# A change to a kernel

A Trainium2 kernel in raw Bass. Each change is traced through the code before it is run; then its result is given, and at the end why.

## The inputs

The reference program's inputs, by name, type and shape:

~~~text
x: float32 [3125, 128]
src: int32 [100000]
dst: int32 [100000]
edge_attr_64: float32 [100000, 64]
edge_type_16: int32 [100000]
L0_gnn_We1: float32 [320, 32]
L0_gnn_be1: float32 [32]
L0_gnn_We2: float32 [32, 128]
L0_gnn_be2: float32 [128]
L0_gnn_Wn1: float32 [256, 64]
L0_gnn_bn1: float32 [64]
L0_gnn_Wn2: float32 [64, 128]
L0_gnn_bn2: float32 [128]
L1_gnn_W: float32 [128, 128]
L1_gnn_a_src: float32 [4, 32]
L1_gnn_a_tgt: float32 [4, 32]
L2_gnn_W: float32 [128, 128]
L2_gnn_a_left: float32 [16, 8]
L2_gnn_a_right: float32 [16, 8]
L2_gnn_bias: float32 [128]
L3_gnn_bases: float32 [8, 128, 128]
L3_gnn_coefficients: float32 [16, 8]
L3_gnn_w_self: float32 [128, 128]
~~~

## The kernel

This version passes the check below. Parts that the changes do not touch are left out, as marked.

~~~python
import math
from contextlib import ExitStack
from itertools import chain
import concourse.bass as bass
from concourse import mybir
ALU = mybir.AluOpType
ACT = mybir.ActivationFunctionType
AX = mybir.AxisListType
F32 = mybir.dt.float32
I32 = mybir.dt.int32
BF16 = mybir.dt.bfloat16
SP, DVE, ACTE = mybir.EngineType.SP, mybir.EngineType.DVE, mybir.EngineType.Activation
F16 = mybir.dt.float16
P = 128
N_NODES = 3125
N_BINS = -(-N_NODES // P)
N_ROWS = N_BINS * P
FULL = N_NODES // P
LAST = N_NODES - FULL * P
D = 128
N_EDGES = 100000
SORT_P = 125
SORT_J = N_EDGES // SORT_P
TILES = 4
BLOCK = TILES * P
HALF_TILES = TILES // 2
HALF = HALF_TILES * P
N_HALVES = (N_EDGES + N_BINS * (HALF - 1)) // HALF
UNROLL = 16
GROUP = 8
WIDE = 2 * GROUP
N_BLOCKS = -(-N_HALVES // (2 * UNROLL)) * UNROLL
N_HALVES = 2 * N_BLOCKS
N_POS = N_BLOCKS * BLOCK
EDGE_D = 64
N_REL, N_BASES = 16, 8
HID1, HID2 = 32, 64
IN_D = EDGE_D + HID1
EPS = 1e-5
BIG = 1e30
DW = 4
# ... lines 42 to 46 left out
CHUNK = 5
# ... lines 48 to 56 left out
    for _ in extra:
# ... lines 58 to 76 left out
class Chain:
    def __init__(self, eng, sem):
        self.eng, self.sem, self.n = eng, sem, 0
    def do(self, ins):
        self.n += 1
        ins.then_inc(self.sem, 1)
        self.eng.wait_ge(self.sem, self.n)
class Core:
# ... lines 85 to 95 left out
    def ps(self, name, shape=(P, 512)):
        return self.ctx.enter_context(self.nc.psum_tensor(f"{self.tag}_ps_{name}", list(shape), F32))
# ... lines 98 to 104 left out
def constants(nc, g):
    with Core(nc, "con") as c:
# ... lines 107 to 109 left out
        def _(gp):
            ch = Chain(gp, s_c)
            ch.do(gp.memset(g.ident[:], 0.0))
            ch.do(gp.affine_select(out=g.ident[:], in_=g.ident[:], compare_op=ALU.not_equal, fill=1.0,
                                   base=0, pattern=[[-1, P]], channel_multiplier=1))
            ch.do(gp.memset(g.ones[:], 1.0))
            ch.do(gp.affine_select(out=g.earlier[:], in_=g.ones[:], compare_op=ALU.is_gt, fill=0.0,
                                   base=0, pattern=[[1, P]], channel_multiplier=-1))
# ... lines 118 to 149 left out
def bin_counts(v, sort, s_count, n):
    for a in range(N_BINS):
        if a >= len(sort.in_bin):
            v.wait_ge(s_count, n + a + 1 - len(sort.in_bin))
        v.tensor_scalar(sort.in_bin[a % len(sort.in_bin)], sort.bin_f[:], float(a), 0.0, ALU.is_equal, ALU.add,
                        accum_out=sort.counts[:, a:a + 1]).then_inc(s_count, 1)
        yield
def block_tables(v, ch, g, sort, turn, bins_i, bins_f, starts):
    s_row, s_col, s_past, s_tab = turn
    total = sort.p_total[:, 0:N_BINS]
    yield ch.do(v.tensor_single_scalar(sort.upto[:], total, float(HALF - 1), ALU.add))
    yield ch.do(v.tensor_copy(sort.blocks_i[:], sort.upto[:]))
    yield ch.do(v.tensor_single_scalar(sort.blocks_i[:], sort.blocks_i[:], HALF.bit_length() - 1,
                                       ALU.logical_shift_right))
    yield ch.do(v.tensor_copy(sort.blocks[:], sort.blocks_i[:]))
# ... lines 165 to 175 stand in the diff
    v.tensor_copy(sort.cols[:, 0:1], sort.p_total[0:N_BINS, P:P + 1])
    ch.do(v.tensor_copy(sort.cols[:, 1:2], sort.p_total[0:N_BINS, 2 * P:2 * P + 1]))
    blocks = g.iota_blocks[0:N_BINS, 0:N_HALVES]
    yield v.tensor_scalar(sort.past[:, 0, :], blocks, sort.cols[:, 0:1], None, ALU.is_ge)
    yield ch.do(v.tensor_scalar(sort.past[:, 1, :], blocks, sort.cols[:, 0:1], sort.cols[:, 1:2], ALU.is_ge, ALU.mult))
    v.sem_inc(s_past, 1)
    yield
    yield
    v.wait_ge(s_tab, 1)
    yield ch.do(v.tensor_single_scalar(bins_f[:], sort.p_pos[:, 0:N_HALVES], float(N_BINS - 1), ALU.min))
    yield v.tensor_copy(bins_i[:], bins_f[0:1, :])
    yield v.scalar_tensor_tensor(starts[:], g.iota_blocks[:, 0:N_HALVES], float(HALF), sort.p_tab[:, 0:N_HALVES],
                                 ALU.mult, ALU.add)
    yield ch.do(v.tensor_scalar(sort.none[:], sort.p_pos[:, 0:N_HALVES], float(N_BINS), float(N_POS),
                                ALU.is_ge, ALU.mult))
    yield ch.do(v.tensor_tensor(starts[:], starts[:], sort.none[:], ALU.add))
def table_turns(pe, g, sort, turn):
    s_row, s_col, s_past, s_tab = turn
    pe.wait_ge(s_row, 1)
    pe.transpose(sort.p_total[0:N_BINS, P:2 * P], sort.upto[:], g.ident[:])
    pe.transpose(sort.p_total[0:N_BINS, 2 * P:3 * P], sort.step[:], g.ident[:]).then_inc(s_col, 1)
def table_sums(pe, g, sort, turn):
    s_row, s_col, s_past, s_tab = turn
# ... lines 199 to 202 left out
def source_words(v, g, s_ord, s_res, s_src):
    def done(n):
        v.wait_ge(s_ord, n)
    v.tensor_tensor(g.X[:], g.X[:], g.H[:], ALU.add).then_inc(s_res, 1)
# ... lines 207 to 212 left out
    for bit in range(1, LEVELS):
        ins = v.tensor_single_scalar(p_i[:, bit:bit + 1], p_i[:, 0:1], bit, ALU.logical_shift_right)
    ins.then_inc(s_ord, 1)
# ... lines 216 to 223 left out
    v.tensor_scalar(g.sign[:, 0:LEVELS], g.sign[:, 0:LEVELS], -2.0, 1.0, ALU.mult, ALU.add).then_inc(s_ord, 1)
    done(6)
    v.tensor_single_scalar(g.less_sign[:], g.sign[:], -1.0, ALU.mult)
    v.tensor_tensor(g.turn_sign[:], g.sign[:, 0:LEVELS], g.sign[:, 1:LEVELS + 1], ALU.mult).then_inc(s_ord, 1)
    for _ in range(SRC_AT - 4):
# ... lines 229 to 236 left out
    v.scalar_tensor_tensor(dst_i, dst_i, float(N_REL), mixed_f, ALU.mult, ALU.add).then_inc(s_ord, 1)
# ... lines 238 to 240 left out
    v.tensor_single_scalar(real, src_i, float(P), ALU.add).then_inc(s_ord, 1)
# ... lines 242 to 255 left out
    counted.bin_f, counted.counts = mixed.bitcast(BF16)[:, 0:SORT_J], g.counts
# ... lines 257 to 267 left out
def relation_weights(v, g, s_in, s_wall):
    v.wait_ge(s_in, 32)
    per_base = g.coef[:].rearrange("p (r b) -> p r b", b=N_BASES)
    wide, n = [D, 4, D], 0
    for r in range(0, N_REL, 4):
        wall = g.wall[:, r:r + 4, :]
        for b in range(N_BASES):
            ge(v, s_wall, n)
            v.tensor_tensor(g.part[:] if b else wall, g.bases[:, b, :].unsqueeze(1).broadcast_to(wide),
                            per_base[:, r:r + 4, b:b + 1].broadcast_to(wide), ALU.mult).then_inc(s_wall, 1)
            n += 1
            yield
            if b:
                v.wait_ge(s_wall, n)
                v.tensor_tensor(wall, wall, g.part[:], ALU.add).then_inc(s_wall, 1)
                n += 1
                yield
def sort_rows(v, ch, here, there, width):
    size = 2
    while size <= width:
# ... lines 288 to 292 left out
        here, there = there, here
        step = half // 2
        while step:
# ... lines 296 to 298 left out
            here, there = there, here
# ... lines 300 to 313 left out
def ordered_rows(v, g, s_ord, n):
    here, there = g.words_in[:].bitcast(F32), g.words[:].bitcast(F32)
    size = 2
    while size <= WORDS:
        step = size // 2
        while step:
# ... lines 320 to 322 left out
            here, there, step = there, here, step // 2
# ... lines 324 to 329 left out
def merged_rows(v, g, s_mrg, s_swap):
    here, there = g.words[:].bitcast(F32), g.words_in[:].bitcast(F32)
# ... lines 332 to 334 left out
    for level in range(1, LEVELS + 1):
        for bit in range(level - 1, -1, -1):
# ... lines 337 to 344 left out
            v.tensor_scalar(turned, other, far, None, ALU.mult).then_inc(s_mrg, 1)
            n += 1
            v.wait_ge(s_mrg, n)
            v.scalar_tensor_tensor(there, here, own, turned, ALU.mult, ALU.min).then_inc(s_mrg, 1)
            n += 1
            here, there = there, here
        yield
        v.wait_ge(s_mrg, n)
        v.tensor_scalar(there, here, g.sign[:, 0:1], None, ALU.mult).then_inc(s_mrg, 1)
        n += 1
        here, there = there, here
        step = WORDS // 2
        while step:
# ... lines 358 to 361 left out
            here, there, step = there, here, step // 2
def swap_rows(sp, g, s_mrg, s_out, s_swap):
    here, there = g.words, g.words_in
    other = g.H[:].rearrange("p a f -> p (a f)")[:, 0:WORDS]
    n = 0
    for level in range(1, LEVELS + 1):
        for bit in range(level - 1, -1, -1):
            ge(sp, s_mrg, n)
            for mine, far in partners(2 ** bit):
                sp.dma_start(other[mine, :], here[far, :].bitcast(F32)).then_inc(s_swap, 16)
            n += 2
            here, there = there, here
        n += 1 + WORDS.bit_length() - 1
        if WORDS.bit_length() % 2:
            here, there = there, here
    sp.wait_ge(s_mrg, n)
    sp.dma_start(g.words_dram.rearrange("(p f) -> p f", p=P), here[:]).then_inc(s_out, 16)
    sp.wait_ge(s_out, 16)
# ... lines 380 to 386 stand in the diff
        ch.do(v.tensor_single_scalar(sort.in_bin[0], sort.bin_f[:], float(a), ALU.is_equal))
        ch.do(v.tensor_tensor_scan(sort.rank[:], sort.in_bin[0], sort.in_bin[0], 0.0, ALU.add, ALU.max))
        ins = v.scalar_tensor_tensor(sort.pick[:, a % PICKS, :], sort.rank[:], sort.base[0:SORT_P, a:a + 1],
                                     sort.in_bin[0], ALU.add, ALU.mult)
        ch.do(ins)
        v.sem_inc(s_pick, 1)
    v.wait_ge(s_pos, N_BINS)
    for n, half in enumerate(HALVES):
        ch.do(v.tensor_copy(pos_i[:, half], sort.p_place[n][0:SORT_P, 0:SORT_J // 2]))
def sum_bins(pe, g, sort, s_pick, s_pos):
    for a in range(N_BINS):
        pe.wait_ge(s_pick, a + 1)
        for n, half in enumerate(HALVES):
            mm = pe.matmul(sort.p_place[n][0:SORT_P, 0:SORT_J // 2], g.ident[0:SORT_P, 0:SORT_P],
                           sort.pick[:, a % PICKS, half], start=(a == 0), stop=(a == N_BINS - 1))
        mm.then_inc(s_pos, 1)
def as_blocks(rec_dram):
    return rec_dram.rearrange("(k p t) w -> p k (t w)", p=P, t=HALF_TILES)
def opening(nc, g, args, edges_dram, rec_d_dram):
    with Core(nc, "ord") as c:
        sort = Shared()
# ... lines 408 to 410 left out
        sort.bin_i = c.sb("bin_i", [SORT_P, SORT_J], I32)
        sort.bin_f, hot = c.sb("bin_f", [SORT_P, SORT_J], BF16), c.sb("hot", [SORT_P, SORT_J])
        sort.in_bin = [c.sb(f"in_bin{n}", [SORT_P, SORT_J], BF16)[:] for n in range(4)]
        sort.rank = c.sb("rank", [SORT_P, SORT_J], F16)
        pos_i = c.sb("pos_i", [SORT_P, SORT_J], I32)
        spare = c.sb("spare", [SORT_K, 12 * BLOCK + 1], I32)[:]
        mixed, tidy = (spare[:, n * BLOCK * DW:(n + 1) * BLOCK * DW].rearrange("p (e w) -> p e w", w=DW) for n in range(2))
        slots_a, slots_b, slot_no, aims = (spare[:, (8 + n) * BLOCK:(9 + n) * BLOCK] for n in range(4))
        row_base = spare[:, 12 * BLOCK:12 * BLOCK + 1].bitcast(F32)
        sort.pick = c.sb("pick", [SORT_P, PICKS, SORT_J])
        sort.counts = c.sb("counts", [SORT_P, N_BINS + 1])
        sort.blocks_i = c.sb("blocks_i", [P, N_BINS], I32)
        sort.blocks, sort.upto, sort.base, sort.step = (
            c.sb(n, [P, N_BINS]) for n in ("blocks", "upto", "base", "step"))
        sort.past, sort.none = c.sb("past", [N_BINS, 2, N_HALVES]), c.sb("none", [P, N_HALVES])
        sort.cols = c.sb("cols", [N_BINS, 2])
        bins_f = c.sb("bins_f", [P, N_HALVES])
        down = c.sb("down", [SORT_P, 1])
        recs = c.sb("recs", [SORT_P, SORT_J, DW], I32)
# ... lines 430 to 438 stand in the diff
                c.sem(n) for n in
                "dst src next z v cnt mm flag recs out emp em done sc id vu w0 upick upos node back aims tidy put "
                "slot mean std rstd h t tc m mc row count".split())
        turn, s_x = c.sems("turn", 4), c.sems("x", N_BINS // CHUNK)
        block = c.block()
        by_edge = "(p j) -> p j"
        chunks = [range(a, min(a + CHUNK, N_BINS)) for a in range(0, N_BINS, CHUNK)]
        groups = [range(a, min(a + 4, N_BINS)) for a in range(0, N_BINS, 4)]
        @block.sync
        def _(sp):
            first, loads = first_weights(g, args), weight_loads(g, args)
            sp.dma_start(dst_i[:], args["dst"].rearrange(by_edge, p=SORT_P)).then_inc(s_dst, 16)
            for bins in chunks:
                last = min(bins[-1] + 1, FULL)
                sp.dma_start(g.X[:, bins[0]:last, :], args["x"][bins[0] * P:last * P, :].rearrange(
                    "(a b) f -> b a f", b=P)).then_inc(s_x[bins[0] // CHUNK], 16)
            sp.wait_ge(s_z, 3)
            sp.dma_start(g.X[0:LAST, FULL, :], args["x"][FULL * P:N_NODES, :]).then_inc(s_x[-1], 16)
            sp.dma_start(next_i[0:SORT_P - 1, :],
                         args["dst"].rearrange(by_edge, p=SORT_P)[1:SORT_P, 0:1],
                         allow_slow_non_contiguous=True).then_inc(s_next, 16)
# ... lines 460 to 468 stand in the diff
                         recs[:].rearrange("p j w -> p (j w)")).then_inc(s_out, 16)
# ... lines 470 to 483 stand in the diff
                    sp.dma_start(mixed, rec_d_dram[blocks, :].rearrange("(k e) w -> k e w", e=BLOCK)
                                 ).then_inc(s_back, 16)
                    sp.wait_ge(s_back, 16 * (3 * n + 1))
                    sp.wait_ge(s_aims, n + 1)
                    sp.dma_start(g.rec_b_dram[blocks, :].rearrange("(k e) w -> k e w", e=BLOCK), tidy
                                 ).then_inc(s_back, 16)
                    sp.dma_start(g.dst_d_dram[blocks].rearrange("(k e) -> k e", e=BLOCK), aims).then_inc(s_back, 16)
                    sp.wait_ge(s_back, 16 * (3 * n + 3))
        @block.scalar
        def _(act):
            act.wait_ge(s_dst, 16)
            act.copy(dst_f, dst_i[:]).then_inc(s_recs, 1)
            for n, bins in enumerate(chunks):
                act.wait_ge(s_x[n], 16 if n + 1 < len(chunks) else 32)
                for a in bins:
                    ins = act.activation(g.H[:, a, :], g.X[:, a, :], ACT.Copy, accum_out=g.mu[:, a:a + 1])
                ins.then_inc(s_mean, 1)
                act.wait_ge(s_mean, 2 * n + 1)
                here = slice(bins[0], bins[-1] + 1)
                act.mul(g.mu[:, here], g.mu[:, here], -1.0 / D).then_inc(s_mean, 1)
                act.wait_ge(s_mean, 2 * n + 2)
                for a in bins:
# ... lines 506 to 537 stand in the diff
            for n, _ in enumerate(bin_counts(v, sort, s_count, 0)):
                if n == N_BINS - 6:
                    v.wait_ge(s_next, 16)
                    ch.do(v.tensor_copy(next_f[:], next_i[:]))
                    v.wait_ge(s_recs, 1)
# ... lines 543 to 558 stand in the diff
            v.tensor_scalar(g.node[:], bins_f[:], float(P), g.iota_p[:], ALU.mult, ALU.add)
# ... lines 560 to 570 stand in the diff
                v.wait_ge(s_slot, 2)
                for n in range(2):
                    v.wait_ge(s_back, 16 * (3 * n + 1))
                    s_u.do(v.tensor_single_scalar(slots_a, mixed[:, :, 1].bitcast(F32), float(4 * BLOCK * N_BINS), ALU.add))
                    s_u.do(v.tensor_single_scalar(slots_a, slots_a, 12, ALU.logical_shift_left))
                    s_u.do(v.tensor_tensor(slots_a, slots_a, slot_no, ALU.bitwise_or))
                    by_node = sort_rows(v, s_u, slots_a.bitcast(F32), slots_b.bitcast(F32), HALF).bitcast(I32)
                    s_u.do(v.tensor_single_scalar(slots_a, by_node, BLOCK - 1, ALU.bitwise_and))
                    s_u.do(v.tensor_scalar(slots_a, slots_a, row_base, float(n * SORT_K * BLOCK), ALU.add, ALU.add))
                    v.sem_inc(s_tidy, 1)
                    v.wait_ge(s_put, 16 * BLOCK * (n + 1))
                    v.tensor_copy(aims, tidy[:, :, 1].bitcast(F32)).then_inc(s_aims, 1)
                    v.wait_ge(s_back, 16 * (3 * n + 3))
        @block.tensor
        def _(pe):
            def turn_nodes(n):
                pe.wait_ge(s_h, n + 1)
                if n >= 2:
                    pe.wait_ge(s_tc, n - 1)
                bins = groups[n]
# ... lines 591 to 619 stand in the diff
            gp.iota(recs[:, :, 2], pattern=[[1, SORT_J]], base=0, channel_multiplier=SORT_J).then_inc(s_id, 1)
            gp.iota(recs[:, :, 3].bitcast(F32), pattern=[[1, SORT_J]], base=0, channel_multiplier=SORT_J,
                    allow_small_or_imprecise_dtypes=True).then_inc(s_id, 1)
            gp.memset(g.rec_d[:], 0).then_inc(s_emp, 1)
            gp.wait_ge(s_emp, 1)
            gp.memset(g.rec_d[:, :, 1:2].bitcast(F32), float(-2 * N_ROWS)).then_inc(s_emp, 1)
            gp.iota(g.words[:], pattern=[[1 << INDEX_BIT, WORDS]], base=0,
                    channel_multiplier=(WORDS // 4) << INDEX_BIT)
            gp.memset(g.acc[:], 0.0)
            gp.wait_ge(s_flag, 1)
            unsorted = gp.value_load(g.unsorted[0:1, 0:1], min_val=0, max_val=1)
            with gp.If(unsorted > 0):
                gp.wait_ge(s_done, 1)
                gp.wait_ge(s_em, 16)
                for j in range(SORT_J):
                    gp.indirect_dma_start(rec_d_dram, bass.IndirectOffsetOnAxis(pos_i[:, j:j + 1], axis=0),
                                          recs[:, j, :], None).then_inc(s_sc, 16)
                gp.iota(slot_no, pattern=[[1, BLOCK]], base=0, channel_multiplier=0).then_inc(s_slot, 1)
# ... lines 638 to 644 left out
def layer_norm(v, ch, g, s_var, s_std):
# ... lines 646 to 653 left out
    v.wait_ge(s_std, 1)
# ... lines 655 to 664 left out
def node_phase(nc, g, layer, tables):
    with Core(nc, f"n{layer}") as c:
        ht = c.sb("ht", [D, N_ROWS])
        wt = c.sb("wt", [D, D])
        p_t = [c.ps(f"t{i}") for i in range(2)]
        p_m = [c.ps(f"m{i}") for i in range(5)]
        s_var, s_std, s_h, s_v = c.sem("var"), c.sem("std"), c.sem("h"), c.sem("v")
        s_t, s_tc, s_w, s_wc, s_m, s_mc, s_tab = (c.sem(n) for n in ("t", "tc", "w", "wc", "m", "mc", "tab"))
        s_row, s_ma = c.sem("row"), c.sem("ma")
        groups = [range(a, min(a + 4, N_BINS)) for a in range(0, N_BINS, 4)]
        if layer in (1, 2):
            heads = 4 if layer == 1 else 8
            f = D // heads
            whole = c.sb("stage", [P, N_BINS, tables.shape[-1]])
            stage = whole[:, :, 0:heads * (f + 1)].rearrange("p a (h f) -> p a h f", h=heads)
        if layer == 3:
            ring = 3
            stage = c.sb("stage", [P, ring, N_REL * D])
# ... lines 683 to 685 left out
            sort.blocks, sort.upto, sort.step = (c.sb(n, [P, N_BINS]) for n in ("blocks", "upto", "step"))
            sort.past, sort.none = c.sb("past", [N_BINS, 2, N_HALVES]), c.sb("none", [P, N_HALVES])
            sort.cols = c.sb("cols", [N_BINS, 2])
            bins_f, first_s = c.sb("bins_f", [P, N_HALVES]), c.sb("first_s", [P, N_HALVES])
            sort.p_before, sort.p_total, sort.p_pos, sort.p_tab = None, c.ps("total"), p_t[0], p_t[1]
            s_cnt, turn = c.sem("cnt"), c.sems("turn", 4)
        block = c.block()
        @block.scalar
        def _(act):
            act.wait_ge(s_var, 1)
            act.activation(g.std[:], g.var[:], ACT.Sqrt).then_inc(s_std, 1)
            for n, bins in enumerate(groups):
                act.wait_ge(s_t, n + 1)
                act.copy(ht[:, bins[0] * P:(bins[-1] + 1) * P],
                         p_t[n % 2][:, 0:len(bins) * P]).then_inc(s_tc, 1)
            if layer in (1, 2):
                for a in range(N_BINS):
                    act.wait_ge(s_m, a + 1)
                    act.copy(stage[:, a, :, 0:f],
                             p_m[a % 4][:, 0:D].rearrange("p (h f) -> p h f", h=heads)).then_inc(s_mc, 1)
            if layer == 3:
                for a in range(N_BINS):
                    for part in (1, 3):
                        n = 5 * a + part
                        act.wait_ge(s_m, n + 1)
                        if part == 1 and a >= ring:
                            act.wait_ge(s_out[a % ring], 16 * (a // ring))
                        act.copy(stage[:, a % ring, (part - 1) * 512:part * 512], p_m[n % 5][:]).then_inc(s_ma, 1)
        @block.tensor
        def _(pe):
            if layer in (2, 3):
                pe.transpose(p_m[3][:, 0:D], (g.w2 if layer == 2 else g.w_self)[:], g.ident[:]).then_inc(s_w, 1)
            pe.wait_ge(s_h, 1)
            for n, bins in enumerate(groups):
                if n >= 2:
                    pe.wait_ge(s_tc, n - 1)
# ... lines 722 to 724 left out
                mm.then_inc(s_t, 1)
# ... lines 726 to 728 left out
            for a in range(N_BINS):
                pe.wait_ge(s_tc, a // 4 + 1)
                lhs = ht[:, a * P:(a + 1) * P]
                def out(parts):
                    nonlocal n_m
                    if layer == 3 and n_m >= 5:
# ... lines 735 to 737 left out
                        else:
                            pe.wait_ge(s_mc, 3 * a_ + part // 2 + 1)
                    if layer != 3 and n_m >= 4:
                        pe.wait_ge(s_mc, n_m - 3)
                    bank = p_m[n_m % (5 if layer == 3 else 4)]
                    for at, w in parts:
                        mm = pe.matmul(bank[:, at:at + w.shape[-1]], lhs, w, start=True, stop=True)
                    mm.then_inc(s_m, 1)
# ... lines 746 to 750 left out
                if layer == 3:
# ... lines 752 to 759 left out
                    if a == SUMS_AT:
                        pe.wait_ge(s_tc, len(groups))
                        table_sums(pe, g, sort, turn)
        @block.vector
        def _(v):
            ch = Chain(v, s_v)
            if layer in (2, 3):
                v.wait_ge(s_w, 1)
                v.tensor_copy(wt[:], p_m[3][:, 0:D]).then_inc(s_wc, 1)
            layer_norm(v, ch, g, s_var, s_std)
            v.sem_inc(s_h, 1)
            if layer == 1:
                v.memset(stage[:, :, :, f], 1.0)
            if layer in (1, 2):
                for side in range(2):
# ... lines 775 to 779 left out
                    for a in range(N_BINS):
                        if side == 0:
                            v.wait_ge(s_mc, a + 1)
                        ins = v.tensor_tensor(prod[:, a], stage[:, a, :, 0:f], a_row, ALU.mult)
# ... lines 784 to 789 left out
            if layer == 3:
                tables_s = source_tables(v, ch, g, sort, turn, bins_f, first_s, s_cnt)
                for a in range(N_BINS):
                    if a:
                        next(tables_s, None)
                    for part in (0, 2, 4):
                        n = 5 * a + part
                        v.wait_ge(s_m, n + 1)
                        if part == 0:
                            v.tensor_tensor(g.X[:, a, :], g.X[:, a, :], p_m[n % 5][:, 0:D],
                                            ALU.add).then_inc(s_mc, 1)
# ... lines 801 to 803 left out
                        v.tensor_copy(stage[:, a % ring, (part - 1) * 512:part * 512],
                                      p_m[n % 5][:]).then_inc(s_mc, 1)
# ... lines 806 to 808 left out
        def _(sp):
            if layer == 3:
                rows = tables.rearrange("(a n r) f -> a n (r f)", a=N_BINS, n=P)
                for a in range(N_BINS):
                    sp.wait_ge(s_mc, 3 * a + 3)
                    sp.wait_ge(s_ma, 2 * a + 2)
                    sp.dma_start(rows[a], stage[:, a % ring, :]).then_inc(s_out[a % ring], 16)
                for n in range(ring):
                    sp.wait_ge(s_out[n], 16 * len(range(n, N_BINS, ring)))
            else:
                sp.wait_ge(s_tab, 1)
                sp.dma_start(tables.rearrange("(a n) f -> n a f", a=N_BINS), whole[:]).then_inc(s_row, 16)
                sp.wait_ge(s_row, 16)
# ... lines 822 to 838 left out
def gather_stages(act, gp, rec, words, index, rows, tables, s_ix, s_g, s_tick, s_free, ring=UNROLL):
    per = 16 * TILES * len(rows)
    def lay(k, q, b):
        ge(act, s_g[b], q * per)
        for n, w in enumerate(words):
            ins = act.copy(index[b][:, n, :], rec[:, bass.ds(k * TILES, TILES), w])
        ins.then_inc(s_ix, 1)
    def gather(k, q, b):
# ... lines 847 to 849 left out
        for n in range(len(rows)):
            for t in range(TILES):
                gp.indirect_dma_start(rows[n][b][:, t, :], None, tables[n],
                                      bass.IndirectOffsetOnAxis(index[b][:, n, t:t + 1], axis=0)).then_inc(s_g[b], 16)
    return lay, gather
def edge_mlp(nc, g, args, edge_attr, edges_dram, rec_d_dram):
    with Core(nc, "mlp") as c:
        hot = [c.sb(f"hot{b}", [P, TILES, P]) for b in range(RING)]
        index = [c.sb(f"index{b}", [P, 2, TILES], I32) for b in range(UNROLL)]
# ... lines 859 to 884 left out
        def _(gp):
# ... lines 886 to 895 left out
        def _(sp):
# ... lines 897 to 900 left out
            def load_run(k, q, b):
# ... lines 902 to 904 left out
                for h, start in halves(k, b):
# ... lines 906 to 911 left out
                    sp.dma_start(row[b][:, tiles, 0:EDGE_D],
                                 edge_attr[bass.ds(start, HALF), :].rearrange("(p t) f -> p t f", p=P)
                                 ).then_inc(s_e[b], 16 * HALF_TILES)
# ... lines 915 to 924 left out
            def load_source(k, q, b):
                if isinstance(k, int) and k == SRC_AT:
                    sp.wait_ge(s_res, 1)
                    for tile, key in zip(g.source, ("src", "dst", "type")):
                        sp.dma_start(tile, args[key].rearrange("(p j) -> p j", p=SORT_P)).then_inc(s_src, 16)
# ... lines 930 to 935 left out
        def _(act):
# ... lines 937 to 941 left out
            def turned(k, q, b):
                act.wait_ge(s_turn, k + 1)
                ge(act, s_h1, k - 1)
                act.copy(row_t[b % 2][:], p_row[0:IN_D, :]).then_inc(s_turned, 1)
# ... lines 946 to 949 left out
            def em_relu(k, q, b):
                act.wait_ge(s_em, k + 1)
                ge(act, s_h2, k - 1)
                act.activation(em[b % 2][:].rearrange("p (h f) -> p h f", h=2), p_em, ACT.Relu,
                               bias=g.be2[:]).then_inc(s_emr, 1)
# ... lines 955 to 960 left out
        def _(pe):
            pe.wait_ge(s_init, 2)
            def turn(k, q, b):
# ... lines 964 to 1029 left out
        def _(v):
# ... lines 1031 to 1037 left out
            def localize(k, q, b):
# ... lines 1039 to 1042 left out
                first, shift = (n[:, bass.ds(2 * k, 2)].unsqueeze(2).broadcast_to(both) for n in (g.first, g.shift))
# ... lines 1044 to 1049 left out
            def make_hot_t(k, q, b):
                v.wait_ge(s_aim[b], 32 * (q + 1))
                ge(v, s_q, k - (RING - 1))
                for h in range(2):
                    ins = aimed(v, g, hot_t[b % RING], aim[b], k, h)
# ... lines 1055 to 1061 left out
            def bring_dst(k, q, b):
                ge(v, s_q, k - (RING - 1))
                tick(v, s_tick)
                for h, a in dst_bins(k, b):
                    ins = v.tensor_copy(dst[b % RING][:, h:h + 1, :], g.dst0[:, bass.ds(a, 1), :])
# ... lines 1067 to 1077 left out
RING = 4
# ... lines 1079 to 1084 left out
def add_sum(nc, v, g, bin_of, p_sum, width, ring, s_sum, s_acc, s_tick):
    bins = halves_of(nc, DVE, bin_of, N_BINS - 1)
    def fn(k, q, b):
        bank = p_sum if ring == 1 else p_sum[b % ring]
# ... lines 1089 to 1096 left out
def finish(nc, g, layer, out=None):
    with Core(nc, f"f{layer}") as c:
# ... lines 1099 to 1101 left out
        def _(v):
            ch = Chain(v, s_v)
            if layer in (1, 2):
# ... lines 1105 to 1111 left out
                for a in range(N_BINS):
                    ins = v.tensor_tensor(tmp[:, a], acc[:, a, :, 0:f],
# ... lines 1114 to 1127 left out
        if out is not None:
            @block.sync
            def _(sp):
# ... lines 1131 to 1134 left out
def relation_sum(nc, g):
    with Core(nc, "rel") as c:
        hot = [c.sb(f"hot{b}", [P, TILES, P]) for b in range(UNROLL)]
        word = [c.sb(f"word{b}", [P, TILES], I32) for b in range(UNROLL)]
        index = [c.sb(f"index{b}", [P, 1, TILES], I32) for b in range(UNROLL)]
# ... lines 1140 to 1149 left out
        def _(sp):
# ... lines 1151 to 1160 left out
        def _(gp):
# ... lines 1162 to 1164 left out
        def _(pe):
# ... lines 1166 to 1175 left out
        def _(v):
# ... lines 1177 to 1195 left out
def softmax_sum(nc, g, args):
    H, f = 4, D // 4
    W = H * (f + 1)
    ROW = W + H
    LANES = GROUP * H
    cells = [P, GROUP, TILES, H]
    with Core(nc, "gat") as c:
        rows = c.sb("row", [P, WIDE, TILES, ROW])
        index = [c.sb(f"index{b}", [P, 1, TILES], I32) for b in range(WIDE)]
# ... lines 1205 to 1217 left out
        p_t, p_iota, p_wgt = c.ps("t"), c.ps("iota"), c.ps("wgt")
# ... lines 1219 to 1236 left out
        def at_end(fn):
            def stage(k, q, b):
# ... lines 1239 to 1242 left out
        def _(gp):
# ... lines 1244 to 1246 left out
        def _(sp):
# ... lines 1248 to 1267 left out
        def _(act):
            lay = gather_stages(act, None, *io, WIDE)[0]
            act.wait_ge(s_init, 4)
            bins = halves_of(nc, ACTE, g.bin_d, N_BINS - 1)
            def bring_tgt(k, q, b):
                ge(act, s_t, k - (WIDE - 1))
                tick(act, s_tick)
                for h, a in bins(k, b):
                    ins = act.copy(tgt[b][:, h:h + 1, :], g.tgt[:, bass.ds(a, 1), 0:H])
                ins.then_inc(s_tgt, 1)
            def bring_local(k, n, b, q):
                ge(act, s_lane, n - 1)
                here = g.rec_d[:, bass.ds((k - (GROUP - 1)) * TILES, GROUP * TILES), 1].bitcast(F32).rearrange(
# ... lines 1281 to 1285 left out
            def to_lanes(k, n, b, q):
                act.wait_ge(s_lane, n + 1)
                ge(act, s_top, n)
                for bank, to in ((p_loc, lane_loc), (p_e, lane_e)):
                    ins = act.copy(in_lane(to), bank[0:LANES, :].rearrange("l (h t p) -> l h t p", h=2, p=P))
# ... lines 1291 to 1309 left out
        def _(pe):
# ... lines 1311 to 1350 left out
        def _(v):
# ... lines 1352 to 1358 left out
            def make_hot_t(k, q, b):
                v.wait_ge(s_aim[b % RING], 32 * (4 * q + b // RING + 1))
                ge(v, s_t, k - (RING - 1))
                for h in range(2):
                    ins = aimed(v, g, hot_t[b % RING], aim[b % RING], k, h)
# ... lines 1364 to 1392 left out
            def subtract(k, n, b, q):
# ... lines 1394 to 1406 left out
            def fades(k, n, b, q):
# ... lines 1408 to 1411 left out
                for h in range(H):
                    ins = v.tensor_tensor_scan(most[:, 1:2 * GROUP + 1, h], keep, mine[:, :, h], most[:, 0:1, h],
# ... lines 1414 to 1445 left out
def attention_sum(nc, g, args):
    heads, f = 8, D // 8
    W, T = heads * (f + 1), heads
    with Core(nc, "att") as c:
        hot = [c.sb(f"hot{b}", [P, TILES, P]) for b in range(UNROLL)]
        index = [c.sb(f"index{b}", [P, 1, TILES], I32) for b in range(UNROLL)]
# ... lines 1452 to 1456 left out
        p_t = [c.ps(f"t{b}") for b in range(2)]
# ... lines 1458 to 1461 left out
        (s_ix, s_init, s_hot, s_turn, s_turned, s_tgt, s_t, s_read, s_val, s_wgt, s_msg, s_sum, s_acc) = (
            c.sem(n) for n in "ix init hot turn turned tgt t read val wgt msg sum acc".split())
# ... lines 1464 to 1557 left out
        g.ident, g.ones, g.earlier = sb("ident", [P, P]), sb("ones", [P, P]), sb("earlier", [P, P])
        g.iota, g.iota_blocks = sb("iota", [P, P]), sb("iota_blocks", [P, N_HALVES])
        g.rec_d = sb("rec_d", [P, N_POS // P, DW], I32)
        g.bin_d, g.bin_s = sb("bin_d", [1, N_HALVES], I32), sb("bin_s", [1, N_HALVES], I32)
        rec_d_dram = dram("rec_d_dram", [N_POS, DW], I32)
# ... lines 1563 to 1570 left out
        g.first, g.shift = sb("first", [P, N_HALVES]), sb("shift", [P, N_HALVES])
        g.wall = sb("wall", [D, N_REL, D])
        edges_dram = dram("edges_dram", [N_EDGES, DW], I32)
        g.X = sb("X", [P, N_BINS, D])
        g.w0 = sb("w0", [D, P])
        g.we1_row = sb("we1_row", [IN_D, HID1])
        g.we2, g.wn1_msg = sb("we2", [IN_D, D]), sb("wn1_msg", [D, 64])
        g.wn2, g.bn2, g.be2, g.bias0 = sb("wn2", [P, D]), sb("bn2", [P, D]), sb("be2", [P, 1]), sb("bias0", [P, P])
# ... lines 1579 to 1581 left out
        g.p_i, g.counts = sb("p_i", [P, LEVELS], I32), sb("counts_s", [SORT_P, N_BINS])
        g.H, g.TMP = sb("H", [P, N_BINS, D]), sb("TMP", [P, N_BINS, D])
        g.mu, g.var, g.std = (sb(n, [P, N_BINS]) for n in ("mu", "var", "std"))
        g.acc = sb("acc", [P, N_BINS, 136])
        g.den, g.tgt = sb("den", [P, N_BINS, 8]), sb("tgt", [P, N_BINS, 8])
        g.dst0 = g.TMP[:, :, 0:IN_D]
        g.tab0, g.tab1, g.tab2 = dram("tab0", [N_ROWS, 32]), dram("tab1", [N_ROWS, 136]), dram("tab2", [N_ROWS, 136])
# ... lines 1589 to 1609 left out
def kernel(**inputs):
# ... lines 1611 to 1616 left out
    for short, name in _INS.items():
        a = _np.ascontiguousarray(inputs[name])
        arrays[f"in_{name}"] = a
        args[short] = nc.dram_tensor(f"in_{name}", a.shape, _mybir.dt.from_np(a.dtype), kind="ExternalInput").ap()
# ... lines 1621 to 1624 left out
~~~

## The check

Each version is built for the chip and then run in the instruction-level simulator with its race detector on. The run must end, and the outputs must be finite and agree with the reference within bounds. A version can fail by a data race, a semaphore race, a deadlock, NaN or inf, wrong values, a read of memory that it has not written, or a refusal by the build. The simulator fills memory that was never written with NaN and refuses most reads of bytes that still belong to an earlier tile.

## Change 1, to the kernel above

~~~diff
--- before.py
+++ after.py
@@ -165,11 +165,6 @@
     yield ch.do(v.tensor_tensor_scan(sort.upto[:], sort.blocks[:], sort.blocks[:], 0.0, ALU.add, ALU.max))
     ch.do(v.scalar_tensor_tensor(sort.step[:], sort.blocks[:], float(-HALF), total, ALU.mult, ALU.add))
     yield v.sem_inc(s_row, 1)
-    if sort.p_before is not None:
-        ch.do(v.tensor_tensor(sort.base[:], sort.upto[:], sort.blocks[:], ALU.subtract))
-        ch.do(v.tensor_scalar(sort.base[:], sort.base[:], float(HALF), -1.0, ALU.mult, ALU.add))
-        ch.do(v.tensor_tensor(sort.base[0:SORT_P, :], sort.base[0:SORT_P, :], sort.p_before[0:SORT_P, 0:N_BINS],
-                              ALU.add))
     yield
     yield
     v.wait_ge(s_col, 1)
@@ -380,7 +375,12 @@
 HALVES = [slice(n * SORT_J // 2, (n + 1) * SORT_J // 2) for n in range(2)]
 PICKS = 2
 SORT_K = N_BLOCKS // 2
-def positions(v, ch, sort, pos_i, s_pick, s_pos):
+def positions(v, ch, sort, pos_i, s_mm, s_pick, s_pos):
+    v.wait_ge(s_mm, 2)
+    ch.do(v.tensor_tensor(sort.base[:], sort.upto[:], sort.blocks[:], ALU.subtract))
+    ch.do(v.tensor_scalar(sort.base[:], sort.base[:], float(HALF), -1.0, ALU.mult, ALU.add))
+    ch.do(v.tensor_tensor(sort.base[0:SORT_P, :], sort.base[0:SORT_P, :], sort.p_before[0:SORT_P, 0:N_BINS],
+                          ALU.add))
     for a in range(N_BINS):
         if a >= PICKS:
             v.wait_ge(s_pos, a - PICKS + 1)
@@ -430,9 +430,10 @@
         dst_f = recs[:, :, 1].bitcast(F32)
         ht, stage = c.sb("ht", [D, N_ROWS]), c.sb("stage", [P, N_BINS, HID1])
         eps = c.sb("eps", [P, 1])
-        sort.p_pos, sort.p_before, sort.p_total, sort.p_tab = (c.ps(n) for n in ("pos", "before", "total", "tab"))
+        sort.p_pos, sort.p_total, sort.p_tab = (c.ps(n) for n in ("pos", "total", "tab"))
         sort.p_place = [sort.p_pos, sort.p_tab]
-        p_t, p_m = [c.ps(f"t{n}") for n in range(2)], [c.ps(f"m{n}") for n in range(2)]
+        p_t, p_m = [c.ps(f"t{n}") for n in range(2)], [c.ps(f"m{n}") for n in range(3)]
+        sort.p_before = p_t[0]
         s_dst, s_src, s_next, s_z, s_v, s_cnt, s_mm, s_flag, s_recs, s_out, s_emp, s_em, s_done, s_sc, s_id, s_vu, \
             s_w0, s_upick, s_upos, s_node, s_back, s_aims, s_tidy, s_put, s_slot, s_mean, s_std, s_rstd, s_h, s_t, \
             s_tc, s_m, s_mc, s_row, s_count = (
@@ -460,9 +461,6 @@
             sp.dma_start(src_i[:], args["src"].rearrange(by_edge, p=SORT_P)).then_inc(s_src, 16)
             for tile, array in first:
                 sp.dma_start(tile, array).then_inc(s_w0, 16)
-            sp.wait_ge(s_emp, 2)
-            sp.dma_start(as_blocks(rec_d_dram), g.rec_d[:].rearrange("p (k t) w -> p k (t w)", t=HALF_TILES)
-                         ).then_inc(s_em, 16)
             sp.wait_ge(s_recs, 2)
             sp.wait_ge(s_id, 2)
             sp.dma_start(edges_dram.rearrange("(p j) w -> p (j w)", p=SORT_P),
@@ -470,14 +468,19 @@
             for tile, array in loads:
                 sp.dma_start(tile, array).then_inc(s_node, 16)
             sp.wait_ge(s_out, 16)
-            sp.wait_ge(s_em, 16)
-            sp.wait_ge(s_mc, len(groups))
-            sp.dma_start(g.tab0.rearrange("(a n) f -> n a f", a=N_BINS), stage[:]).then_inc(s_row, 16)
+            table = g.tab0.rearrange("(a n) f -> n a f", a=N_BINS)
+            for n in (3, len(groups) - 1):
+                bins = slice(0 if n == 3 else 16, groups[n][-1] + 1)
+                sp.wait_ge(s_mc, n + 1)
+                sp.dma_start(table[:, bins, :], stage[:, bins, :]).then_inc(s_row, 16)
             sp.wait_ge(s_node, 16 * len(loads))
-            sp.wait_ge(s_row, 16)
+            sp.wait_ge(s_row, 32)
             sp.wait_ge(s_flag, 1)
             unsorted = sp.value_load(g.unsorted[0:1, 0:1], min_val=0, max_val=1)
             with sp.If(unsorted > 0):
+                sp.wait_ge(s_emp, 2)
+                sp.dma_start(as_blocks(rec_d_dram), g.rec_d[:].rearrange("p (k t) w -> p k (t w)", t=HALF_TILES)
+                             ).then_inc(s_em, 16)
                 sp.wait_ge(s_sc, 16 * SORT_J)
                 for n in range(2):
                     blocks = slice(n * SORT_K * BLOCK, (n + 1) * SORT_K * BLOCK)
@@ -506,32 +509,28 @@
                     ins = act.activation(g.TMP[:, a, :], g.X[:, a, :], ACT.Square, bias=g.mu[:, a:a + 1],
                                          accum_out=g.var[:, a:a + 1])
             ins.then_inc(s_std, 1)
+            act.wait_ge(s_std, 1)
+            act.activation(g.std[:], g.var[:], ACT.Sqrt, scale=1.0 / D, bias=eps[:]).then_inc(s_std, 1)
             act.wait_ge(s_src, 16)
             act.copy(recs[:, :, 0], src_i[:]).then_inc(s_recs, 1)
-            act.wait_ge(s_std, 1)
-            act.activation(g.std[:], g.var[:], ACT.Sqrt, scale=1.0 / D, bias=eps[:]).then_inc(s_std, 1)
             act.wait_ge(s_rstd, 2)
-            for bins in groups:
-                for a in bins:
-                    ins = act.activation(g.H[:, a, :], g.X[:, a, :], ACT.Relu, bias=g.std[:, a:a + 1],
-                                         scale=g.var[:, a:a + 1])
-                ins.then_inc(s_h, 1)
-            for n, bins in enumerate(groups):
-                act.wait_ge(s_t, n + 1)
-                act.copy(ht[:, bins[0] * P:(bins[-1] + 1) * P], p_t[n % 2][:, 0:len(bins) * P]).then_inc(s_tc, 1)
-            for n, bins in enumerate(groups):
-                act.wait_ge(s_m, n + 1)
-                made = p_m[n % 2][:, 0:len(bins) * P].rearrange("p (a f) -> p a f", f=P)
-                here = slice(bins[0], bins[-1] + 1)
-                act.copy(stage[:, here, :], made[:, :, 0:HID1])
-                act.copy(g.dst0[:, here, :], made[:, :, HID1:P]).then_inc(s_mc, 1)
+            for n in range(len(groups) + 1):
+                if n < len(groups):
+                    for a in groups[n]:
+                        ins = act.activation(g.H[:, a, :], g.X[:, a, :], ACT.Relu, bias=g.std[:, a:a + 1],
+                                             scale=g.var[:, a:a + 1])
+                    ins.then_inc(s_h, 1)
+                if n:
+                    bins = groups[n - 1]
+                    act.wait_ge(s_t, n)
+                    act.copy(ht[:, bins[0] * P:(bins[-1] + 1) * P],
+                             p_t[(n - 1) % 2][:, 0:len(bins) * P]).then_inc(s_tc, 1)
         @block.vector
         def _(v):
             ch = Chain(v, s_v)
             v.memset(next_i[:], N_NODES).then_inc(s_z, 1)
             v.memset(g.X[:, FULL, :], 0.0).then_inc(s_z, 1)
             v.memset(eps[:], EPS)
-            v.memset(g.bias0[:, 0:HID1], 0.0)
             v.tensor_copy(g.we1_row[EDGE_D:IN_D, :], g.ident[EDGE_D:IN_D, EDGE_D:IN_D]).then_inc(s_z, 1)
             v.wait_ge(s_dst, 16)
             bin_numbers(v, ch, sort, dst_i)
@@ -543,16 +542,26 @@
                     v.tensor_tensor(hot[:, 0:SORT_J - 1], dst_f[:, 0:SORT_J - 1], dst_f[:, 1:SORT_J], ALU.is_gt)
                     ch.do(v.tensor_tensor(hot[:, SORT_J - 1:SORT_J], dst_f[:, SORT_J - 1:SORT_J], next_f[:], ALU.is_gt))
                     ch.do(v.tensor_reduce(down[:], hot[:], AX.X, ALU.max))
+                    v.wait_ge(s_std, 2)
+                    v.reciprocal(g.var[:], g.std[:]).then_inc(s_rstd, 1)
+                    v.wait_ge(s_rstd, 1)
+                    v.tensor_tensor(g.std[:], g.mu[:], g.var[:], ALU.mult).then_inc(s_rstd, 1)
             v.wait_ge(s_count, N_BINS)
             ch.do(v.tensor_copy(sort.counts[:, N_BINS:N_BINS + 1], down[:]))
             v.sem_inc(s_cnt, 1)
-            v.wait_ge(s_std, 2)
-            v.reciprocal(g.var[:], g.std[:]).then_inc(s_rstd, 1)
-            v.wait_ge(s_rstd, 1)
-            v.tensor_tensor(g.std[:], g.mu[:], g.var[:], ALU.mult).then_inc(s_rstd, 1)
-            v.wait_ge(s_mm, 2)
-            for _ in block_tables(v, ch, g, sort, turn, g.bin_d, bins_f, g.first):
-                pass
+            def keep_nodes(n):
+                bins = groups[n]
+                here, wide = slice(bins[0], bins[-1] + 1), [P, len(bins), IN_D]
+                made = p_m[n % 3][:, 0:len(bins) * P].rearrange("p (a f) -> p a f", f=P)
+                v.wait_ge(s_m, n + 1)
+                v.tensor_copy(stage[:, here, :], made[:, :, 0:HID1])
+                v.tensor_tensor(g.dst0[:, here, :], made[:, :, HID1:P],
+                                g.bias0[:, HID1:P].unsqueeze(1).broadcast_to(wide), ALU.add).then_inc(s_mc, 1)
+            v.wait_ge(s_w0, 80)
+            v.wait_ge(s_mm, 1)
+            for n, _ in enumerate(block_tables(v, ch, g, sort, turn, g.bin_d, bins_f, g.first)):
+                if n in (5, 10, 13):
+                    keep_nodes((5, 10, 13).index(n))
             v.tensor_scalar(g.shift[:], bins_f[:], float(-P), 1.0, ALU.mult, ALU.add)
             v.memset(g.keep[:, 0:1], 0.0)
             v.tensor_tensor(g.keep[:, 1:N_HALVES], bins_f[:, 1:N_HALVES], bins_f[:, 0:N_HALVES - 1], ALU.is_equal)
@@ -560,11 +569,13 @@
             ch.do(v.tensor_single_scalar(sort.none[0:1, :], g.first[0:1, :], float(N_EDGES - HALF), ALU.min))
             v.tensor_copy(g.start[:], sort.none[0:1, :])
             ch.do(v.tensor_single_scalar(g.unsorted[:], sort.p_total[0:1, N_BINS:N_BINS + 1], 1.0, ALU.min))
+            for n in range(3, len(groups)):
+                keep_nodes(n)
             v.sem_inc(s_flag, 1)
             unsorted = v.value_load(g.unsorted[0:1, 0:1], min_val=0, max_val=1)
             with v.If(unsorted > 0):
                 s_u = Chain(v, s_vu)
-                positions(v, s_u, sort, pos_i, s_upick, s_upos)
+                positions(v, s_u, sort, pos_i, s_mm, s_upick, s_upos)
                 v.wait_ge(s_out, 16)
                 s_u.do(v.memset(recs[:, :, 3:4].bitcast(F32), float(2 * N_POS)))
                 v.sem_inc(s_done, 1)
@@ -591,29 +602,37 @@
                 for a in bins:
                     mm = pe.transpose(p_t[n % 2][:, (a - bins[0]) * P:(a - bins[0] + 1) * P], g.H[:, a, :], g.ident[:])
                 mm.then_inc(s_t, 1)
+            def send_nodes(n):
+                pe.wait_ge(s_tc, n + 1)
+                if n >= 3:
+                    pe.wait_ge(s_mc, n - 2)
+                bins = groups[n]
+                for a in bins:
+                    mm = pe.matmul(p_m[n % 3][:, (a - bins[0]) * P:(a - bins[0] + 1) * P],
+                                   ht[:, a * P:(a + 1) * P], g.w0[:], start=True, stop=True)
+                mm.then_inc(s_m, 1)
+            pe.wait_ge(s_w0, 80)
+            turn_nodes(0)
+            turn_nodes(1)
+            send_nodes(0)
             pe.wait_ge(s_cnt, 1)
-            pe.matmul(sort.p_before[:, 0:N_BINS + 1], g.earlier[0:SORT_P, :], sort.counts[:],
-                      start=True, stop=True).then_inc(s_mm, 1)
             pe.matmul(sort.p_total[:, 0:N_BINS + 1], g.ones[0:SORT_P, :], sort.counts[:],
                       start=True, stop=True).then_inc(s_mm, 1)
+            turn_nodes(2)
             table_turns(pe, g, sort, turn)
-            turn_nodes(0)
+            send_nodes(1)
+            turn_nodes(3)
             table_sums(pe, g, sort, turn)
-            for n in range(1, len(groups)):
-                turn_nodes(n)
-            pe.wait_ge(s_w0, 80)
-            for n, bins in enumerate(groups):
-                pe.wait_ge(s_tc, n + 1)
-                if n >= 2:
-                    pe.wait_ge(s_mc, n - 1)
-                for a in bins:
-                    bank = p_m[n % 2][:, (a - bins[0]) * P:(a - bins[0] + 1) * P]
-                    pe.matmul(bank, g.ones[0:1, :], g.bias0[0:1, :], start=True, stop=False)
-                    mm = pe.matmul(bank, ht[:, a * P:(a + 1) * P], g.w0[:], start=False, stop=True)
-                mm.then_inc(s_m, 1)
+            for n in range(2, len(groups)):
+                send_nodes(n)
+                if n + 2 < len(groups):
+                    turn_nodes(n + 2)
             pe.wait_ge(s_flag, 1)
             unsorted = pe.value_load(g.unsorted[0:1, 0:1], min_val=0, max_val=1)
             with pe.If(unsorted > 0):
+                pe.wait_ge(s_tc, len(groups))
+                pe.matmul(sort.p_before[:, 0:N_BINS + 1], g.earlier[0:SORT_P, :], sort.counts[:],
+                          start=True, stop=True).then_inc(s_mm, 1)
                 sum_bins(pe, g, sort, s_upick, s_upos)
         @block.gpsimd
         def _(gp):
~~~

### Trace

1. The diff by hunk:
   - `block_tables`: the three `sort.base` lines and the `p_before` test go.
   - `positions`: takes `s_mm`, waits `s_mm` 2, computes `sort.base`.
   - PSUM: `before` is dropped, `p_m` grows from 2 to 3, `sort.p_before = p_t[0]`.
   - Sync: the `rec_d` to `rec_d_dram` DMA (`s_emp`, `s_em`) moves into the `If`; `tab0` is stored in two parts, `s_row` 32.
   - Scalar: Sqrt before the `recs` copy; Relu and `ht` copies interleaved; the `p_m` copies leave.
   - Vector: the `bias0` memset goes; the reciprocal moves into the count loop; `keep_nodes` evacuates `p_m`, adds `bias0` and increments `s_mc`; `s_mm` wait is now 1.
   - Tensor: `send_nodes` with ring 3, no bias matmul, tables interleaved, `p_before` matmul under `If`.

2. PSUM space. Banks are pos, total, tab, t0, t1, m0, m1, m2, which is 8 banks of [128, 512] fp32. The Trainium skill's PSUM page gives 8 banks of 2 KiB per partition, so it fits exactly. `sort.p_before = p_t[0]` comes after `p_t` is made.

3. Yield numbering in `block_tables`, since `keep_nodes` hangs on it. 0 upto, 1 copy, 2 shift, 3 blocks, 4 scan, 5 after `v.sem_inc(s_row, 1)`, 6 and 7 bare, then `v.wait_ge(s_col, 1)`, 8 past 0, 9 past 1, then `s_past` is incremented, 10 and 11 bare, then `v.wait_ge(s_tab, 1)`, 12 bins_f, 13 bins_i, 14 starts, 15 none, 16 starts. Thus `keep_nodes(0)` follows the `s_row` increment, `keep_nodes(1)` follows the `s_past` increment, and `keep_nodes(2)` follows the `s_tab` wait. Groups are 7 (six of 4 bins, one of 1), and 3 to 6 are kept after the tables.

4. Could the engines deadlock?
   - ACT: up to `s_std` 2 it needs `s_dst` and `s_x`, and `s_src` before the `recs` copy, all fed by SP. SP's only early block is `s_z` 3, from DVE's first instructions.
   - DVE: at count step 19 it waits `s_next`, `s_recs` 1, `s_std` 2. None needs `s_rstd`. It then raises `s_rstd` to 2, and ACT enters its loop.
   - ACT loop: trip 0 gives `s_h` 1; trip 1 gives `s_h` 2, then waits `s_t` 1 and gives `s_tc` 1; trip n gives `s_h` n+1 and `s_tc` n; trip 7 waits `s_t` 7.
   - PE: turn 0 (`s_h` 1), turn 1 (`s_h` 2), send 0 (`s_tc` 1), then `s_cnt` 1 and `s_mm` 1. Before these it needs only ACT trips 0 and 1, and `s_w0` 80 from SP's loads.
   - DVE raises `s_cnt` before its `s_mm` 1 wait, so that closes.
   - PE turn 2 needs `s_h` 3 and `s_tc` 1; `table_turns` needs `s_row`, given before `keep_nodes(0)`, whose `s_m` 1 is already issued.
   - Send 1 (`s_tc` 2) gives `s_m` 2 for `keep_nodes(1)`; turn 3 needs `s_h` 4, `s_tc` 2. `table_sums` needs `s_past`, given before `keep_nodes(1)`. Its body is left out.
   - Send 2 (`s_tc` 3) gives `s_m` 3 for `keep_nodes(2)`; turn 4 needs `s_h` 5, `s_tc` 3. Send 3 needs `s_mc` 1, send 6 needs `s_mc` 4 from `keep_nodes(3)`, which needs only `s_m` 4. The last turn, 6, is issued after send 4. No cycle.

5. Bank reuse. Does send 3 overwrite `p_m[0]` under a DVE read? It waits `s_mc` n−2 = 1, raised by `keep_nodes(0)`'s second instruction; the preceding `stage` copy is earlier on a strict FIFO, and the Vector page has the next operation start only once the pipe is empty. Sends 4, 5, 6 need 2, 3, 4, each the keep of n−3. For `p_t`, turn n waits `s_tc` n−1, the copy of group n−2. Both close.

6. `p_total`. Its first reads follow `s_mm` 1. The transposes into columns P to 3P wait `s_row`, given after `ch.do` of `step`, the last early read. Between `s_row` and `s_col` DVE touches only `p_m[0]`, another bank. The final `unsorted` read of column 25 has no later PE write to race with.

7. `s_mm` meaning changed: can wait 1 be met by the wrong matmul? The only unconditional increment is the total matmul; the second is in the `If`, after `s_flag`, which DVE gives after its wait. PE's order gives 1 then 2.

8. Unsorted branch. PE waits `s_tc` 7 before writing `p_t[0]`, so ACT's last copy of group 6 out of it is done. DVE waits `s_mm` 2 before `sort.base`. `upto`, `blocks` and `counts` are not rewritten by any printed line after the tables. `sum_bins` writes `p_pos` and `p_tab` only after `s_upick`, later than their table reads. The printed call passes the new argument in the right place.

9. The moved `rec_d` store. GpSimd's scatter still waits `s_em` 16, now fed inside SP's `If`; SP reaches it after `s_flag`, and needs `s_emp` 2, which GpSimd raises before its own `s_flag` wait. SP then waits `s_sc`. No cycle. On the sorted path `rec_d_dram` stays unwritten. Formerly it held only blank records there, since the real ones are scattered only in the `If`. The loads of the next phase are left out; no printed line reads it on the sorted path.

10. Table store. `s_mc` 4 means bins 0 to 15 are in `stage`; 7 means 16 to 24. Slices 0:16 and 16:25 cover 25. `s_row` 32 is the full count of both DMAs, so sharing one semaphore is harmless.

11. Statistics. ACT waits `s_std` 1 before Sqrt reads `var`. `eps` is memset ahead of the `s_z` 3 increment; SP waits that before the last x DMA, and ACT waited `s_x[4]` at 32. `std`, `mu`, `var` are read by DVE after `s_std` 2, and ACT reads the results after `s_rstd` 2.

12. `keep_nodes` operands. `made` is [128, len, 128]; columns 0:32 go to `stage`, 32:128 (96 wide = IN_D) to `dst0`. The add has one PSUM input and one SBUF input, legal for VectorE. `dst0` lies in `TMP`, which ACT's Square filled before `s_std`, ordered through `s_rstd`, `s_h`, `s_m`. The removed zero bias for columns 0:32 leaves `stage` equal to the plain product.

13. Who writes `bias0[:, 32:128]` on all 128 partitions? The old matmul read only `g.bias0[0:1, :]`; the new add reads every row, after `v.wait_ge(s_w0, 80)`. The body of `first_weights` is left out. The tile is `[P, P]`, allocated next to `bn2` as `[P, D]`, and the old memset covered all partitions, which fits a load broadcast over partitions. The printed lines show no single-row load. Columns 0:32 are no longer written, but no printed line reads them now.

14. Weighing. Every wait traced in steps 4 to 11 closes. The riskiest new access is the read of `bias0` on partitions 1 to 127, ordered by `v.wait_ge(s_w0, 80)` but resting on an unseen load; next is the sorted path without `rec_d_dram`. Nothing printed makes either fail, so the forecast is a pass.

Verdict before the run: it passes the check (chance of passing: 80 in 100).

### Result

The version passed the check. It also gave the right result on a Trainium2 chip.

## Why change 1 passed

A near version read memory that it had not written, or went out of bounds:

~~~text
RuntimeError: Attempt to read data for sbuf tensor ord_stage (id: 82) accessed memory that's partially uninitialized
~~~

From that version to this one:

~~~diff
--- before.py
+++ after.py
@@ -561,6 +561,6 @@
             v.wait_ge(s_mm, 1)
             for n, _ in enumerate(block_tables(v, ch, g, sort, turn, g.bin_d, bins_f, g.first)):
-                if n in (6, 10, 13):
-                    keep_nodes((n - 4) // 3 if n < 13 else 2)
+                if n in (5, 10, 13):
+                    keep_nodes((5, 10, 13).index(n))
             v.tensor_scalar(g.shift[:], bins_f[:], float(-P), 1.0, ALU.mult, ALU.add)
             v.memset(g.keep[:, 0:1], 0.0)
~~~

The easiest place to break is the link between the `s_mc` count and which bins of `stage` are filled. `s_mc` counts calls of `keep_nodes`; it does not say for which group. SP waits for `s_mc` 4 and then stores `stage[:, 0:16, :]`, so calls 1 to 4 must be groups 0, 1, 2, 3. The line that ensures this is `keep_nodes((5, 10, 13).index(n))`, which gives 0, 1, 2 at yields 5, 10, 13; `for n in range(3, len(groups))` supplies 3 to 6.

The near version computed `(n - 4) // 3 if n < 13 else 2` at 6, 10, 13. That is 2 // 3 = 0, then 6 // 3 = 2, then 2. Group 1 was never copied, so bins 4 to 7 of `stage` and of `g.dst0` were not written by `keep_nodes`, while `s_mc` could still reach 4, so the wait before the first store does not catch it. The message names `ord_stage` as partially uninitialized; it does not name the reader, which is likely SP's first store into `g.tab0`.

The rule comes from the code (a semaphore counts increments, not their contents) and from the message. The order also holds: `s_row` and `s_past` are raised before the calls at yields 5 and 10, and sends 3 to 6 wait `s_mc` 1 to 4.

The trace in hindsight. The forecast was right. Steps 3 and 10 decided it: the yields place groups 0, 1, 2 at 5, 10, 13, and "`s_mc` 4 means bins 0 to 15 are in `stage`" holds because the first four calls are groups 0, 1, 2 and 3. The last step ranked the `bias0` read as riskiest instead.

Step 5 is overstated: "the next operation start only once the pipe is empty". The Vector page adds that an operation not held starts earlier; the support left is the strict FIFO. The other counts recompute correctly: 8 banks, yields 0 to 16, count step 19, 7 groups, 96 columns.

Step 4 rested on the unseen body of `table_sums`, step 13 on that of `first_weights`. The pass settles that `bias0` was readable on the rows used. It settles that the sorted path does not need `rec_d_dram` blanked only if the inputs run took that path, which the text does not show.

To carry over. When evacuation of a ring of PSUM groups is spread over the steps of another generator and one counting semaphore releases the store, evaluate the index expression at every trigger step and check that each group occurs exactly once, in order, before the count that the store waits for.
